# A change to a kernel

A Trainium2 kernel in raw Bass. Each change is traced through the code before it is run; then its result is given, and at the end why.

## The inputs

From the reference program:

~~~python
kernel_name = 'mk_macaron_d2_jaxref_r8_45e3f5'
~~~

The reference program's inputs, by name, type and shape:

~~~text
L0_attn_x: float32 [1, 1024, 256]
L0_attn_Wq: float32 [256, 256]
L0_attn_bq: float32 [256]
L0_attn_Wk: float32 [256, 256]
L0_attn_bk: float32 [256]
L0_attn_Wv: float32 [256, 256]
L0_attn_bv: float32 [256]
L0_attn_Wo: float32 [256, 256]
L0_attn_bo: float32 [256]
L0_ffn_gate_w: float32 [2, 256]
L0_ffn_w_gate: float32 [2, 1024, 256]
L0_ffn_w_up: float32 [2, 1024, 256]
L0_ffn_w_down: float32 [2, 256, 1024]
L1_attn_in_proj_w: float32 [1344, 256]
L1_attn_conv_w: float32 [768, 1, 4]
L1_attn_conv_b: float32 [768]
L1_attn_dt_bias: float32 [64]
L1_attn_A_log: float32 [64]
L1_attn_D: float32 [64]
L1_attn_norm_w: float32 [512]
L1_attn_out_proj_w: float32 [256, 512]
L1_ffn_rw1: float32 [256, 128]
L1_ffn_rw2: float32 [128, 8]
L1_ffn_w1: float32 [8, 256, 1024]
L1_ffn_b1: float32 [8, 1024]
L1_ffn_w2: float32 [8, 1024, 256]
L1_ffn_b2: float32 [8, 256]
~~~

## The kernel

This version passes the check below. Parts that the changes do not touch are left out, as marked.

~~~python
from contextlib import ExitStack
import concourse.bass as bass
from concourse import mybir
F32 = mybir.dt.float32
F16 = mybir.dt.float16
BF16 = mybir.dt.bfloat16
I32 = mybir.dt.int32
U32 = mybir.dt.uint32
ALU = mybir.AluOpType
ACT = mybir.ActivationFunctionType
AX = mybir.AxisListType
P = 128
T = 1024
D = 256
NT = T // P
KD = D // P
FF = 1024
CF = FF // P
E0, E1 = 2, 8
TOP1, TOP2 = 1, 2
NB0 = T * TOP1 // P + E0 - 1
NB1 = T * TOP2 // P + E1 - 1
BANK = 512
# ... lines 24 to 29 left out
        self.sem, self.base = sem, base
# ... lines 31 to 34 left out
        self.eng, self.sem, self.n = eng, sem, 0
# ... lines 36 to 39 left out
class Region:
    def __init__(self, tensor, size):
        self.tensor, self.size, self.at = tensor, size, 0
    def take(self, shape, dt, parts=P):
        n = 1
        for s in shape:
            n *= s
        width = {F32: 4, I32: 4, U32: 4, F16: 2, BF16: 2}[dt]
        size = (n * width + 31) // 32 * 32
        assert self.at + size <= self.size, ("region is full", self.at + size, self.size)
        ap = self.tensor[0:parts, self.at // 4:(self.at + size) // 4]
        if dt != F32:
            ap = ap.bitcast(dt)
        self.at += size
        ap = ap[:, 0:n]
        if len(shape) > 1:
            names = "abcd"[:len(shape)]
            ap = ap.rearrange(f"p ({' '.join(names)}) -> p {' '.join(names)}", **dict(zip(names, shape)))
        return ap
class Ctx:
# ... lines 60 to 62 left out
    def sem(self, name, total):
        if name not in self.sems:
            self.sems[name], self.counted[name] = self.stack.enter_context(self.nc.semaphore(name)), 0
        self.counted[name] += total
        return Count(self.sems[name], self.counted[name] - total)
    def sb(self, name, shape, dt):
        return self.stack.enter_context(self.nc.sbuf_tensor(name, shape, dt))
def layernorm_stage(c, x_done, x_count, XN):
# ... lines 71 to 74 left out
    s_hi = c.sem("ln_hi", NT)
    s_lo = c.sem("ln_lo", NT)
    X, XTh, XTl = c.X, c.XTh, c.XTl
    stats, mv, veps, sd, rstd = c.ln_stats, c.ln_mv, c.ln_veps, c.ln_sd, c.ln_rstd
    def dve(eng):
        link = c.dve_link
        eng.wait_ge(*x_done(x_count))
        for t in range(NT):
            ins = eng.bn_stats(stats[:, t, :], X[:, t, :])
        link(ins)
        for t in range(NT):
            ins = eng.bn_aggr(mv[:, t, :], stats[:, t, :])
        link(ins)
        eng.tensor_scalar(veps[:, :], mv[:, :, 1], EPS, None, ALU.add).then_inc(s_var.sem, 1)
        eng.wait_ge(*s_sd(1))
        link(eng.reciprocal(rstd[:, :], sd[:, :]))
        for t in range(NT):
            eng.tensor_scalar(XN[:, t, :], X[:, t, :], mv[:, t, 0:1], rstd[:, t:t + 1],
                              ALU.subtract, ALU.mult).then_inc(s_xn.sem, 1)
        for t in range(NT):
            eng.wait_ge(*s_hi(t + 1))
            eng.tensor_tensor(XTl[:, :, t * P:(t + 1) * P], pst(t), XTh[:, :, t * P:(t + 1) * P],
                              ALU.subtract).then_inc(s_lo.sem, 1)
    def pst(t):
        return c.bank(6 + t % 2)[:, 0:D].rearrange("p (k t) -> p k t", k=KD)
    def act(eng):
        eng.wait_ge(*s_var(1))
        eng.activation(sd[:, :], veps[:, :], ACT.Sqrt).then_inc(s_sd.sem, 1)
        for t in range(NT):
            eng.wait_ge(*s_tps(t + 1))
            eng.activation(XTh[:, :, t * P:(t + 1) * P], pst(t), ACT.Copy).then_inc(s_hi.sem, 1)
    def pe(eng):
        for t in range(NT):
            eng.wait_ge(*s_xn(t + 1))
            if t >= 2:
                eng.wait_ge(*s_lo(t - 1))
# ... lines 111 to 113 left out
    return dict(dve=dve, act=act, pe=pe, xn=s_xn, hi=s_hi, lo=s_lo)
def split_weights(c, jobs, stage, hi_engine=None, lo_engine=None, after=None):
    chunks = []
    for src, hi, lo in jobs:
        n = src.shape[1]
        w = min(n, stage.shape[2])
        for a in range(0, n, w):
            chunks.append((src, hi, lo, a, min(w, n - a)))
    n = len(chunks)
    s_in = [c.sem(("alone" if hi_engine is None else "split") + f"_in{i}", 16 * ((n + 1 - i) // 2)) for i in range(2)]
    s_hi = c.sem("split_hi", n)
    s_lo = c.sem("split_lo", n)
    def sync(eng):
        for i, (src, hi, lo, a, w) in enumerate(chunks):
            if i < 2 and after is not None:
                eng.wait_ge(*after)
            if i >= 2:
                eng.wait_ge(*s_lo(i - 1))
            eng.dma_start(stage[0:src.shape[0], i % 2, 0:w], src[:, a:a + w]).then_inc(s_in[i % 2].sem, 16)
    def hi_part(eng):
        for i, (src, hi, lo, a, w) in enumerate(chunks):
            eng.wait_ge(*s_in[i % 2](16 * (i // 2 + 1)))
            p = src.shape[0]
            if hi_engine == "act":
                ins = eng.activation(hi[:, a:a + w], stage[0:p, i % 2, 0:w], ACT.Copy)
            else:
                ins = eng.tensor_copy(hi[:, a:a + w], stage[0:p, i % 2, 0:w])
            ins.then_inc(s_hi.sem, 1)
            if hi_engine == lo_engine:
                lo_step(eng, i)
    def lo_step(eng, i):
        src, hi, lo, a, w = chunks[i]
        eng.wait_ge(*s_hi(i + 1))
        eng.tensor_tensor(lo[:, a:a + w], stage[0:src.shape[0], i % 2, 0:w], hi[:, a:a + w],
                          ALU.subtract).then_inc(s_lo.sem, 1)
# ... lines 149 to 151 left out
    def alone(eng, begin, end):
        if after is not None:
            eng.wait_ge(*after)
        for i in range(begin, end + 2):
            if i >= begin + 2:
                eng.wait_ge(*s_in[i % 2](16 * (i // 2)))
                src, hi, lo, a, w = chunks[i - 2]
                eng.tensor_copy(hi[:, a:a + w], stage[0:src.shape[0], i % 2, 0:w]).then_inc(s_hi.sem, 1)
                lo_step(eng, i - 2)
                eng.wait_ge(*s_lo(i - 1))
            if i < end:
                src, hi, lo, a, w = chunks[i]
                eng.dma_start(stage[0:src.shape[0], i % 2, 0:w], src[:, a:a + w]).then_inc(s_in[i % 2].sem, 16)
    if hi_engine is None:
        return dict(alone=alone, done=s_lo, count=len(chunks))
    progs = {"sync": sync, hi_engine: hi_part}
# ... lines 168 to 174 stand in the diff
    NYG = 4
    lg = region.take([NT, E], F32)
    sm = region.take([NT, 4], F32)
    pr = region.take([NT, E], F32)
    ex = region.take([NT, E], F32)
    cand = region.take([NT, E], F32)
    mk = [region.take([NT, E], F32) for _ in range(TOPK)]
    mk16 = [region.take([NT, E], F16) for _ in range(TOPK)]
    wk = region.take([TOPK, NT], F32)
    wkh = region.take([TOPK, NT], F32)
    slotf = region.take([TOPK, NT], F32)
    sloti = region.take([TOPK, NT], U32)
# ... lines 187 to 196 left out
    h = region.take([2, FF], F32)
# ... lines 198 to 201 left out
    if not gated:
# ... lines 203 to 206 left out
        act_e = region.take([TOPK, E], F32)
        coefT = region.take([T], F32, parts=2 * E)
    n = lambda name, total: c.sem("moe_" + name, total)
    s_hid = n("hid", 0 if gated else T // BANK)
    s_hida = n("hida", 0 if gated else T // BANK)
# ... lines 212 to 218 left out
    s_sc = n("sc", 16 * NT * TOPK)
# ... lines 220 to 222 left out
    s_xl = n("xl", NB if gated else 2 * NB)
    s_h1 = n("h1", NB)
    s_a = n("a", NB if gated else 0)
# ... lines 226 to 232 left out
    s_yg = [n(f"yg{i}", 16 * (NT * TOPK // NYG)) for i in range(NYG)]
    s_add = n("add", NT * TOPK)
    s_xd = n("xd", NT)
    s_cf = n("cf", 0 if gated else 1)
    s_cft = n("cft", 0 if gated else 1)
    s_cfc = n("cfc", 0 if gated else T // BANK)
    s_bt = n("bt", 0 if gated else NT)
    s_bts = n("bts", 0 if gated else NT)
    HALVES = T // BANK
    def pe(eng):
        L["pe"](eng)
        for ready in W["router_ready"]:
            eng.wait_ge(*ready)
        if gated:
            eng.wait_ge(*L["lo"](NT))
            for t in range(NT):
                tok = slice(t * P, (t + 1) * P)
                i = 0
                for k in range(KD):
                    for a, b in ((c.XTh, W["gh"]), (c.XTh, W["gl"]), (c.XTl, W["gh"])):
# ... lines 253 to 256 left out
        else:
            for s in range(HALVES):
                eng.wait_ge(*L["lo"]((s + 1) * NT // HALVES))
                tok = slice(s * BANK, (s + 1) * BANK)
                i = 0
                for k in range(KD):
                    for a, b in ((W["r1h"], c.XTh), (W["r1l"], c.XTh), (W["r1h"], c.XTl)):
# ... lines 264 to 266 left out
            for t in range(NT):
                eng.wait_ge(*s_hida(t // (NT // HALVES) + 1))
                ins = eng.matmul(c.bank(5)[:, t * E:(t + 1) * E], hid[:, t * P:(t + 1) * P], W["r2"],
# ... lines 270 to 272 left out
        for t in range(NT):
            out = c.bank(4)[:, t * E:(t + 1) * E]
            todo = [(c.before16, k, t) for k in range(TOPK)] + [(c.ones16, k, u) for u in range(t) for k in range(TOPK)]
            for i, (m, k, u) in enumerate(todo):
                eng.matmul(out, m[:, :], mk16[k][:, u, :], start=(i == 0), stop=(i == len(todo) - 1))
        for k in range(TOPK):
# ... lines 279 to 282 left out
        if not gated:
# ... lines 284 to 289 left out
            W["bias_pe"](eng)
        eng.wait_ge(*s_eb(1))
        def turn_x(b, p):
            eng.wait_ge(*s_xg[p](16 * (b // 2 + 1) if isinstance(b, int) else b * 8 + 16 - 8 * p))
            if not isinstance(b, int) or b > 0:
                eng.wait_ge(*s_xl(b if gated else 2 * b))
# ... lines 296 to 298 left out
        def first(b, p):
            e = eng.value_load(ebi[0:1, bass.ds(b, 1)], min_val=0, max_val=E - 1)
            eng.wait_ge(*s_xl(b + 1 if gated else 2 * b + 2))
            mats = W["first"]
            for m, (wh, wl, row) in enumerate(mats):
                for s in range(FF // BANK):
                    out = c.bank(2 * m + s) if gated else c.bank(2 * p + s)
                    i, last = 0, 3 * KD - 1 + (row is not None)
                    if row is not None:
                        eng.matmul(out, selb[:, p, :], row[:, s * BANK:(s + 1) * BANK], start=True, stop=False)
                        i = 1
                    for k in range(KD):
                        at = bass.ds(e * (KD * FF) + (k * FF + s * BANK), BANK)
                        for a, w in ((xgh, wh), (xgh, wl), (xgl, wh)):
                            ins = eng.matmul(out, a[:, p, k, :], w[:, at], start=(i == 0), stop=(i == last))
# ... lines 314 to 323 left out
        def second(b, p, first_use=False):
# ... lines 325 to 327 left out
            w2h, w2l = W["second"]
            i = 0
            for q in range(2):
                eng.wait_ge(*s_hl(2 * b + q + 1))
                for j in range(half):
                    at = bass.ds(e * (CF * D) + (q * half + j) * D, D)
                    for a, w in ((hTh, w2h), (hTh, w2l), (hTl, w2h)):
                        ins = eng.matmul(c.bank(6)[:, 0:D], a[:, q * half + j, :], w[:, at],
# ... lines 336 to 338 left out
        for ready in W["block_ready"]:
            eng.wait_ge(*ready)
        def step(b, p, first_use=False, x=True):
# ... lines 342 to 345 left out
            second(b, p, first_use)
# ... lines 347 to 357 left out
        second(NB - 1, 0)
        if not gated:
            for t in range(NT):
                if t >= 2:
                    eng.wait_ge(*s_bts(t - 1))
                eng.matmul(c.bank(t % 2)[:, 0:D], coefT[:, t * P:(t + 1) * P], W["cb"], start=True, stop=True)\
                    .then_inc(s_bt.sem, 1)
    assert NB % 2 == 1
    def act(eng):
        L["act"](eng)
        if not gated:
            for s in range(HALVES):
                eng.wait_ge(*s_hid(s + 1))
                eng.activation(hid[:, s * BANK:(s + 1) * BANK], c.bank(s), ACT.Gelu).then_inc(s_hida.sem, 1)
        eng.wait_ge(*s_d(1))
        eng.activation(ex[:, :, :], lg[:, :, :], ACT.Exp).then_inc(s_ex.sem, 1)
        if not gated:
            eng.wait_ge(*s_cft(1))
# ... lines 376 to 381 stand in the diff
        def block_act(b, p):
            eng.wait_ge(*s_h1(b + 1))
            if gated:
                eng.activation(h[:, p, :], c.banks(0, 2), ACT.Silu).then_inc(s_a.sem, 1)
            else:
                eng.activation(h[:, p, :], c.banks(2 * p, 2), ACT.Gelu).then_inc(s_h.sem, 1)
        def block_h(b, p):
            for q in range(2):
                eng.wait_ge(*s_ht(2 * b + q + 1))
                eng.activation(hTh[:, q * 4:q * 4 + 4, :], c.bank(4 + q).rearrange("p (j t) -> p j t", j=4), ACT.Copy)\
                    .then_inc(s_hh.sem, 1)
        def step(b, p, x=True):
            block_h(b, p)
            block_act(b + 1, 1 - p)
            if x:
                block_x(b + 2, p)
        block_x(0, 0)
        block_x(1, 1)
        block_act(0, 0)
        with eng.Fori(0, NB // 2 - 1) as i:
            step(2 * i, 0)
            step(2 * i + 1, 1)
        step(NB - 3, 0)
        step(NB - 2, 1, x=False)
        block_h(NB - 1, 0)
    def dve(eng):
        L["dve"](eng)
        link = c.dve_link
        full3 = lambda ap: ap.unsqueeze(2).to_broadcast([P, NT, E])
        eng.wait_ge(*s_lg(1))
        lgp = c.bank(5)[:, 0:NE].rearrange("p (t e) -> p t e", e=E)
        link(eng.tensor_reduce(sm[:, :, 0], lgp, AX.X, ALU.max))
        eng.tensor_tensor(lg[:, :, :], lgp, full3(sm[:, :, 0]), ALU.subtract).then_inc(s_d.sem, 1)
        eng.wait_ge(*s_ex(1))
        link(eng.tensor_reduce(sm[:, :, 1], ex[:, :, :], AX.X, ALU.add))
        link(eng.reciprocal(sm[:, :, 2], sm[:, :, 1]))
        link(eng.tensor_tensor(pr[:, :, :], ex[:, :, :], full3(sm[:, :, 2]), ALU.mult))
        for k in range(TOPK):
            link(eng.tensor_reduce(wk[:, k, :], pr[:, :, :], AX.X, ALU.max))
            link(eng.tensor_tensor(tmp[:, :, :], pr[:, :, :], full3(wk[:, k, :]), ALU.is_equal))
            link(eng.scalar_tensor_tensor(cand[:, :, :], tmp[:, :, :], -16.0, c.iota_e[E], ALU.mult, ALU.add))
            link(eng.tensor_reduce(sm[:, :, 3], cand[:, :, :], AX.X, ALU.min))
            link(eng.tensor_tensor(mk[k][:, :, :], cand[:, :, :], full3(sm[:, :, 3]), ALU.is_equal))
            if k + 1 < TOPK:
                link(eng.scalar_tensor_tensor(pr[:, :, :], mk[k][:, :, :], -4.0, pr[:, :, :], ALU.mult, ALU.add))
        for k in range(TOPK):
# ... lines 428 to 432 left out
        if TOPK == 2:
# ... lines 434 to 437 left out
        link(eng.tensor_tensor(cmp8[:, :, :], nblk[:, 3, :].unsqueeze(2).to_broadcast([P, E, NT]),
                               c.step128[:, :].unsqueeze(1).to_broadcast([P, E, NT]), ALU.is_gt))
        link(eng.tensor_reduce(nblk[:, 0, :], cmp8[:, :, :], AX.X, ALU.add))
# ... lines 441 to 443 left out
        link(eng.tensor_tensor(nblk[:, 2, :], nblk[:, 1, :], nblk[:, 0, :], ALU.subtract))
        link(eng.tensor_scalar(nblk[:, 2, :], nblk[:, 2, :], float(P), None, ALU.mult))
        link(eng.tensor_tensor(full[:, :, :], c.bank(4)[:, 0:NE].rearrange("p (t e) -> p t e", e=E),
                               nblk[:, 2, :].unsqueeze(1).to_broadcast([P, NT, E]), ALU.add))
        for k in range(TOPK):
            link(eng.tensor_tensor(tmp[:, :, :], mk[k][:, :, :], full[:, :, :], ALU.mult))
            link(eng.tensor_reduce(slotf[:, k, :], tmp[:, :, :], AX.X, ALU.add))
        eng.tensor_copy(sloti[:, :, :], slotf[:, :, :]).then_inc(s_slot.sem, 1)
        link(eng.tensor_tensor(ebc[:, :, :], c.iota_b[:, 0:NB].unsqueeze(2).to_broadcast([P, NB, E]),
                               nblk[:, 1, :].unsqueeze(1).to_broadcast([P, NB, E]), ALU.is_ge))
        link(eng.tensor_reduce(ebf[:, :], ebc[:, :, :], AX.X, ALU.add))
        eng.tensor_scalar(ebi[:, :], ebf[:, :], float(E - 1), None, ALU.min).then_inc(s_eb.sem, 1)
        if not gated:
            link(eng.tensor_scalar(sel[:, :], ebf[0:2 * E, :], float(E - 1), c.row_expert[0:2 * E, :], ALU.min, ALU.is_equal))
            link(eng.tensor_copy(act_e[:, 0, :], cnt))
            link(eng.tensor_scalar(act_e[:, :, :], act_e[:, :, :], 0.5, None, ALU.is_gt))
            for k in range(TOPK):
                link(eng.tensor_scalar(tmp[:, :, :], mk[k][:, :, :], -1.0, 1.0, ALU.mult, ALU.add))
                link(eng.tensor_tensor(tmp[:, :, :], tmp[:, :, :], act_e[:, k, :].unsqueeze(1).to_broadcast([P, NT, E]), ALU.mult))
                for a, m in ((0, tmp), (E, mk[k])):
                    dst = coef[:, :, a:a + E]
                    if k == 0:
                        link(eng.tensor_tensor(dst, m[:, :, :], full3(wk[:, k, :]), ALU.mult))
                    else:
                        link(eng.tensor_tensor(cand[:, :, :], m[:, :, :], full3(wk[:, k, :]), ALU.mult))
# ... lines 469 to 474 stand in the diff
                eng.tensor_copy(selb[:, p, :], sel[:, bass.ds(b, 1)].to_broadcast([2 * E, P])).then_inc(s_xl.sem, 1)
            eng.tensor_tensor(xgl[:, p, :, :], c.bank(7)[:, 0:D].rearrange("p (k t) -> p k t", k=KD), xgh[:, p, :, :],
                              ALU.subtract).then_inc(s_xl.sem, 1)
        def block_gate(b, p):
            if gated:
                eng.wait_ge(*s_a(b + 1))
                eng.tensor_tensor(h[:, p, :], h[:, p, :], c.banks(2, 2), ALU.mult).then_inc(s_h.sem, 1)
        def block_h(b, p):
            for q in range(2):
                eng.wait_ge(*s_hh(2 * b + q + 1))
                eng.tensor_tensor(hTl[:, q * 4:q * 4 + 4, :], c.bank(4 + q).rearrange("p (j t) -> p j t", j=4),
                                  hTh[:, q * 4:q * 4 + 4, :], ALU.subtract).then_inc(s_hl.sem, 1)
# ... lines 487 to 509 left out
        for t in range(NT):
            for k in range(TOPK):
                g = t * TOPK + k
                eng.wait_ge(*s_yg[g % NYG](16 * (g // NYG + 1)))
                eng.scalar_tensor_tensor(c.X[:, t, :], yg[:, g % NYG, :], wkh[:, k, t:t + 1], c.X[:, t, :],
                                         ALU.mult, ALU.add).then_inc(s_add.sem, 1)
                eng.wait_ge(*s_add(g + 1))
            if not gated:
                eng.wait_ge(*s_bt(t + 1))
                eng.scalar_tensor_tensor(c.X[:, t, :], c.bank(t % 2)[:, 0:D], 0.5, c.X[:, t, :], ALU.mult, ALU.add)\
# ... lines 520 to 522 left out
    def pool(eng):
# ... lines 524 to 526 left out
        for t in range(NT):
            for k in range(TOPK):
                eng.indirect_dma_start(c.xg_dram[0:NB * P, :], bass.IndirectOffsetOnAxis(ap=sloti[:, k, t:t + 1], axis=0),
                                       XN[:, t, :], None).then_inc(s_sc.sem, 16)
        if meanwhile is not None:
            meanwhile(eng)
        for p in range(2):
            eng.wait_ge(*s_ys[p](16 * ((NB + 1 - p) // 2)))
        for t in range(NT):
            for k in range(TOPK):
                g = t * TOPK + k
# ... lines 538 to 541 left out
    def sync(eng):
        eng.wait_ge(*s_sc(16 * NT * TOPK))
        def load(b, p, free=True):
            if free:
                eng.wait_ge(*s_xt(b - 1))
            eng.dma_start(xg[:, p, :], c.xg_dram[bass.ds(b * P, P), :]).then_inc(s_xg[p].sem, 16)
        def store(b, p):
            eng.wait_ge(*s_yo(b + 1))
            eng.dma_start(c.yg_dram[bass.ds(b * P, P), :], yo[:, p, :]).then_inc(s_ys[p].sem, 16)
        load(0, 0, False)
        load(1, 1, False)
        load(2, 0)
        with eng.Fori(0, NB // 2 - 1) as i:
            load(2 * i + 3, 1)
            store(2 * i, 0)
            load(2 * i + 4, 0)
            store(2 * i + 1, 1)
        store(NB - 3, 0)
        store(NB - 2, 1)
        store(NB - 1, 0)
    return dict(pe=pe, act=act, dve=dve, pool=pool, sync=sync, done=s_xd, count=NT)
def l1_weights(c, A, stage, w1_split, w2_stored, w1_h, w1_l, w2_h, w2_l, rr_h, rr_l, rw2, brow, cb, region, after):
    b1l = region.take([FF], F16, parts=E1)
    split = split_weights(c, [(A["b1row"], brow[0:E1, :], b1l)], stage, "pool", "pool")
    n = lambda name, total: c.sem("bias_" + name, total)
    s_in = n("in", 16 * 4)
# ... lines 568 to 579 left out
    def sync(eng):
        for w in after:
            eng.wait_ge(*w)
        eng.dma_start(rw2, A["rw2"]).then_inc(s_in.sem, 16)
        eng.dma_start(gb[:, :, :], A["b1col"].rearrange("p (e c) -> p e c", e=E1)).then_inc(s_in.sem, 16)
        eng.dma_start(b2s, A["b2"]).then_inc(s_in.sem, 16)
        eng.dma_start(cb[E1:2 * E1, :], A["b2"]).then_inc(s_in.sem, 16)
        split["sync"](eng)
        for w in w2_stored:
            eng.wait_ge(*w)
        half = w2_h.shape[1] // 2
        for a in (0, half):
            for dst, src in ((w2_h, "w2h_dram"), (w2_l, "w2l_dram")):
                eng.dma_start(dst[:, a:a + half], A[src][:, a:a + half]).then_inc(s_w2.sem, 16)
        eng.wait_ge(*split["done"](1))
        eng.dma_start(brow[E1:2 * E1, :], b1l).then_inc(s_row.sem, 16)
    def bias_act(eng):
        eng.wait_ge(*s_in(64))
        eng.activation(gb[:, :, :], gb[:, :, :], ACT.Gelu).then_inc(s_g.sem, 1)
    def bias_pe(eng):
# ... lines 600 to 602 left out
        for e in range(E1):
            for j in range(CF):
                at = slice(e * CF * D + j * D, e * CF * D + (j + 1) * D)
                for g, w in ((gz_h, w2_h), (gz_h, w2_l), (gz_l, w2_h)):
                    ins = eng.matmul(c.bank(6)[0:E1, 0:D], g[:, e, j, :], w[:, at], start=(i == 0), stop=(i == last))
# ... lines 608 to 610 left out
    def bias_dve(eng):
# ... lines 612 to 618 left out
        for e in range(E1):
            ins = eng.tensor_tensor(diag(gz_l, e), gb[:, e, :], diag(gz_h, e), ALU.subtract)
# ... lines 621 to 623 left out
    stage_ = dict(sync=sync, pool=split["pool"])
    W = dict(r1h=rr_h, r1l=rr_l, r2=rw2, router_ready=[w1_split["done"](1), s_in(64)], first=[(w1_h, w1_l, brow)], second=(w2_h, w2_l),
             block_ready=[w1_split["done"](w1_split["count"]), s_w2(64), s_row(16)], cb=cb,
             bias_pe=bias_pe, bias_act=bias_act, bias_dve=bias_dve)
    return stage_, W
# ... lines 629 to 634 left out
def attention_weights(c, A, region):
    mats, jobs = {}, []
    for m in ("wq", "wk", "wv", "wo"):
        mats[m] = tuple(region.take([KD * D], F16) for _ in range(2))
        jobs.append((A[m], *mats[m]))
    return {m: tuple(x.rearrange("p (k e) -> p k e", k=KD) for x in v) for m, v in mats.items()}, jobs
def attention_stage(c, x_done, x_count, A, region, mats, mats_ready, stage, stage_free, before_heads):
# ... lines 642 to 652 left out
    at = region.at
    qk = {m: tuple(region.take([KD, T], F16) for _ in range(2)) for m in ("wq", "wk")}
    region.at = at
    pt = region.take([RING, BANK], F32)
    ct = region.take([2, T], F32, parts=VW)
    region.at = max(region.at, at + 4 * KD * T * 2)
# ... lines 659 to 663 left out
    zero = region.take([1], F16)
# ... lines 665 to 671 left out
    L = layernorm_stage(c, x_done, x_count, XN)
# ... lines 673 to 707 left out
    def sync(eng):
        eng.wait_ge(*x_done(x_count))
# ... lines 710 to 713 left out
        for j, (m, order) in enumerate((("wq", (0, 0, 1)), ("wk", (0, 1, 0)))):
            for e in range(KD):
                eng.wait_ge(*s_pl(4 * j + 2 * e + 2))
                for g, part in enumerate(order):
# ... lines 718 to 720 left out
        def load(h, p, first_use=False):
            if not first_use:
                eng.wait_ge(*s_st((h - 1) * NP))
            for m, dst in (("wq", qs), ("wk", ks)):
                src = A[m + "_dram"][:, bass.ds(h * DK, DK), :]
                eng.dma_start(dst[0:QK_ROWS, p, :], src).then_inc(s_ld[p].sem, 16)
# ... lines 727 to 731 left out
        def w2_in(h, p):
            eng.dma_start(stage[:, p, :], A["w2"][:, bass.ds(h * W2_CHUNK, W2_CHUNK)]).then_inc(s_wi[p].sem, 16)
        def w2_out(h, p):
            for dst, src in (("w2h_dram", w2h), ("w2l_dram", w2l)):
                eng.dma_start(A[dst][:, bass.ds(h * W2_CHUNK, W2_CHUNK)], src[:, p, :]).then_inc(s_ws[p].sem, 16)
# ... lines 737 to 752 left out
        for e in range(KD):
            eng.dma_start(num[:, e, :], A["num_dram"][e * P:(e + 1) * P, :]).then_inc(s_bk.sem, 16)
            heads = H0 // KD
            eng.dma_start(den[:, e, :], A["den_dram"][e * heads:(e + 1) * heads, :].unsqueeze(1)
                          .to_broadcast([heads, DK, T])).then_inc(s_bk.sem, 16)
    def pe(eng):
        L["pe"](eng)
        eng.wait_ge(*mats_ready)
        for j, (m, e, s) in enumerate(PROJ):
            tok = slice(s * BANK, (s + 1) * BANK)
            eng.wait_ge(*L["lo"]((s + 1) * NT // 2))
            if j >= 2:
                eng.wait_ge(*s_pl(j - 1))
            wh, wl = mats[m]
# ... lines 767 to 866 left out
    def act(eng):
        L["act"](eng)
        eng.wait_ge(*s_c(64))
        for j, (m, e, s) in enumerate(PROJ):
            eng.wait_ge(*s_pj(j + 1))
            b = 0 if m == "wq" else 1
            eng.activation(qk[m][0][:, e, s * BANK:(s + 1) * BANK], c.bank(j % 2), ACT.Identity, bias=bias[:, b, e:e + 1])\
                .then_inc(s_ph.sem, 1)
        def row(h, p):
            eng.wait_ge(*s_mr(h + 1))
            slot = (p + NT) % 2
            eng.activation(qs[MAX_ROW:MAX_ROW + 1, p, :], c.banks(2 * slot, 2)[MAX_ROW:MAX_ROW + 1, :], ACT.Copy)\
                .then_inc(s_mc.sem, 1)
        def head(h, p, first_use=False, last=False):
            for j, (k, a, w) in enumerate(PIECES):
                eng.wait_ge(*s_st(h * NP + j + 1))
                if not first_use or j >= RING:
                    eng.wait_ge(*s_pv(h * NP + j - RING + 1))
                eng.activation(pt[:, j % RING, 0:w], c.bank(4 + j % 2)[:, 0:w], ACT.Exp, scale=DK ** -0.5).then_inc(s_ex.sem, 1)
            if not last:
                row(h + 1, 1 - p)
        row(0, 0)
        head(0, 0, True)
        head(1, 1)
        with eng.Fori(1, H0 // 2 - 1) as i:
            head(2 * i, 0)
            head(2 * i + 1, 1)
        head(H0 - 2, 0)
        head(H0 - 1, 1, last=True)
        for k in range(KD):
            eng.wait_ge(*s_nm(k + 1))
            eng.activation(c.XTh[:, k, :], num[:, k, :], ACT.Copy).then_inc(s_nh.sem, 1)
    def dve(eng):
# ... lines 900 to 915 left out
        for j, (m, e, s) in enumerate(PROJ):
# ... lines 917 to 919 left out
            eng.scalar_tensor_tensor(qk[m][1][:, e, tok], c.bank(j % 2), bias[:, b, e:e + 1], qk[m][0][:, e, tok],
                                     ALU.add, ALU.subtract).then_inc(s_pl.sem, 1)
# ... lines 922 to 925 left out
        def maxima(h, p):
            for u in range(NT):
                slot = (p + u) % 2
                eng.wait_ge(*s_sm(h * NT + u + 1))
                eng.tensor_reduce(mx[:, p, u:u + 1], c.banks(2 * slot, 2)[:, 0:(u + 1) * P], AX.X, ALU.max).then_inc(s_mx.sem, 1)
# ... lines 931 to 954 left out
        for k in range(KD):
            eng.wait_ge(*s_nh(k + 1))
            eng.tensor_tensor(c.XTl[:, k, :], num[:, k, :], c.XTh[:, k, :], ALU.subtract).then_inc(s_nl.sem, 1)
        for t in range(NT):
            eng.wait_ge(*s_o(t + 1))
            eng.tensor_tensor(c.X[:, t, :], c.bank(t % 2)[:, 0:D], c.X[:, t, :], ALU.add).then_inc(s_oa.sem, 1)
            eng.wait_ge(*s_oa(t + 1))
            eng.tensor_tensor(c.X[:, t, :], c.X[:, t, :], bo[:, :], ALU.add).then_inc(s_xd.sem, 1)
    def pool(eng):
# ... lines 964 to 977 left out
        def split_w2(h, p, first_use=False):
# ... lines 979 to 982 left out
            eng.tensor_tensor(w2h[:, p, :], stage[:, p, :], zero32[:, :].to_broadcast([P, W2_CHUNK]), ALU.add).then_inc(s_wh.sem, 1)
            eng.wait_ge(*s_wh(h + 1))
            eng.tensor_tensor(w2l[:, p, :], stage[:, p, :], w2h[:, p, :], ALU.subtract).then_inc(s_wl.sem, 1)
# ... lines 986 to 994 left out
    return dict(pe=pe, act=act, dve=dve, pool=pool, sync=sync, done=s_xd, count=NT,
                w2_stored=[s_ws[p](16 * H0) for p in range(2)])
# ... lines 997 to 1009 left out
    return dict(w2h_dram=(P, E1 * CF * D, F16), w2l_dram=(P, E1 * CF * D, F16), wq_dram=(3, H0 * DK, T, F16), wk_dram=(3, H0 * DK, T, F16), num_dram=(H0 * DK, T, F32), den_dram=(H0, T, F32))
# ... lines 1011 to 1016 left out
def mixer_stage(c, x_done, x_count, A, region, region2, stage, after):
    n = lambda name, total: c.sem("mix_" + name, total)
    take, take2 = region.take, region2.take
    wo_h, wo_l = (take2([INTER // P * D], F16) for _ in range(2))
    wg_h, wg_l = (take2([KD * (INTER + NH)], F16) for _ in range(2))
    at = region2.at
    wx_h, wx_l = (take2([KD * XC], F16) for _ in range(2))
    end = region2.at
    region2.at = at
# ... lines 1026 to 1028 left out
    region2.at = max(end, region2.at)
    at = region2.at
    XN = take2([NT, D], F32)
    region2.at = at
    v = take2([2, T], F32)
    th = take2([2, T], F32)
    region2.at = at
# ... lines 1036 to 1041 left out
    region2.at = at + 4 * 4 * T
# ... lines 1043 to 1121 left out
    def sync(eng):
        for w in after:
            eng.wait_ge(*w)
        eng.wait_ge(*x_done(x_count))
        for dst, name in ((conv[:, :, :], "mix_conv"), (vec[:, :, :], "mix_vec"), (masks[:, :, :], "mix_masks")):
            eng.dma_start(dst, A[name].rearrange("p (a b) -> p a b", a=dst.shape[1])).then_inc(s_c.sem, 16)
        eng.dma_start(low[:, :], A["mix_low"]).then_inc(s_c.sem, 16)
        split["sync"](eng)
        eng.wait_ge(*s_ed(1))
        eng.wait_ge(*s_bl(3))
        eng.wait_ge(*s_tc(8))
        eng.dma_start(normw[:, :], A["mix_norm"]).then_inc(s_nw.sem, 16)
    three = lambda x, w: ((x[0], w[0]), (x[0], w[1]), (x[1], w[0]))
    def pe(eng):
        L["pe"](eng)
        xT = (c.XTh, c.XTl)
        eng.wait_ge(*split["done"](split["count"]))
# ... lines 1139 to 1148 left out
        for ch in range(NX):
            if ch >= 2:
                eng.wait_ge(*s_cv(ch - 1))
            for q in range(T // BANK):
                eng.wait_ge(*L["lo"]((q + 1) * NT // 2))
# ... lines 1154 to 1228 left out
        def gate(t, first):
# ... lines 1230 to 1237 left out
        def tile(t, p, first=False, last=False):
# ... lines 1239 to 1267 left out
    def act(eng):
# ... lines 1269 to 1277 left out
        def turned(ch):
            for q in range(2):
                eng.wait_ge(*s_tp(2 * ch + q + 1))
                src = c.bank(4 + q).rearrange("p (t n) -> p t n", t=4)
                if ch < 4:
                    eng.activation(xt[:, 4 * q:4 * q + 4, ch * P:(ch + 1) * P], src, ACT.Copy).then_inc(s_tc.sem, 1)
# ... lines 1284 to 1294 left out
        for i, ch in enumerate((4, 5)):
            eng.wait_ge(*s_si(ch + 1))
            eng.activation(tiles(2 * i), v[:, ch % 2, :].rearrange("p (t n) -> p t n", t=NT), ACT.Copy).then_inc(s_bh.sem, 1)
# ... lines 1298 to 1308 left out
        def m_hi(t, u, first):
# ... lines 1310 to 1312 left out
            eng.activation(mh[:, u % 2, :, :].rearrange("p h l -> p (h l)"), lx[:, u % 2, :], ACT.Copy).then_inc(s_mh.sem, 1)
        def state(t, k):
            eng.wait_ge(*s_s(2 * t + k + 1))
            eng.activation(Sh[:, :], S[:, :], ACT.Copy).then_inc(s_sh.sem, 1)
        def y_hi(t):
            eng.wait_ge(*s_yt(t + 1))
            eng.activation(yT[:, 0, :, :], c.bank(7).rearrange("p (k t) -> p k t", t=P), ACT.Copy).then_inc(s_yh.sem, 1)
# ... lines 1320 to 1322 left out
        def x_hi(t, p):
            eng.wait_ge(*s_xf(t + 1))
            eng.activation(xhl[:, p, :, 0:HD], xf.rearrange("p (h d) -> p h d", d=HD), ACT.Copy).then_inc(s_xh.sem, 1)
        def tile(t, p, first=False, last=False):
# ... lines 1327 to 1330 left out
            eng.activation(xddh[:, :], xf, ACT.Copy).then_inc(s_xdh.sem, 1)
# ... lines 1332 to 1356 left out
    def dve(eng):
# ... lines 1358 to 1362 left out
        over_t = lambda i: vec[:, i, :].unsqueeze(1).to_broadcast([P, NT, NH])
# ... lines 1364 to 1396 left out
        for i, ch in enumerate((4, 5)):
# ... lines 1398 to 1400 left out
            eng.tensor_tensor(bc[:, :, 2 * i + 1, :], v[:, ch % 2, :].rearrange("p (t n) -> p t n", t=NT), bc[:, :, 2 * i, :],
                              ALU.subtract).then_inc(s_bl.sem, 1)
        eng.wait_ge(*s_bh(3))
        for q in range(2):
            ins = eng.tensor_tensor(bc[:, 4 * q:4 * q + 4, 5, :], c.bank(4 + q).rearrange("p (t n) -> p t n", t=4),
                                    bc[:, 4 * q:4 * q + 4, 4, :], ALU.subtract)
# ... lines 1407 to 1417 left out
        per_head = lambda ap, t: ap[:, bass.ds(t, 1), :].rearrange("p o h -> p (o h)").unsqueeze(2).to_broadcast([P, NH, HD])
        def dt_x(t, p):
# ... lines 1420 to 1422 left out
            eng.tensor_tensor(xhl[:, p, :, HD:], heads(xf), xhl[:, p, :, 0:HD], ALU.subtract).then_inc(s_xl.sem, 1)
        def decay_x(t, first):
# ... lines 1425 to 1429 left out
            eng.tensor_tensor(xddl[:, :], xf, xddh[:, :], ALU.subtract).then_inc(s_xdl.sem, 1)
        def times_g(t, u):
            eng.wait_ge(*s_lx(t * UNITS + u + 1))
            x = lx[:, u % 2, :].rearrange("p (h l) -> p h l", l=Q)
            eng.tensor_tensor(x, x, gm[:, :].unsqueeze(1).to_broadcast([P, HU, Q]), ALU.mult).then_inc(s_m.sem, 1)
        def m_lo(t, u, first):
            eng.wait_ge(*s_mh(t * UNITS + u + 1))
            eng.tensor_tensor(ml[:, u % 2, :, :].rearrange("p h l -> p (h l)"), lx[:, u % 2, :],
                              mh[:, u % 2, :, :].rearrange("p h l -> p (h l)"), ALU.subtract).then_inc(s_ml.sem, 1)
        def state(t, k):
            tot = etot[:, k, bass.ds(t, 1), :].rearrange("p o h -> p (o h)").unsqueeze(2).to_broadcast([P, NH, HD])
# ... lines 1441 to 1445 left out
            eng.tensor_tensor(Sl[:, :], S[:, :], Sh[:, :], ALU.subtract).then_inc(s_sl.sem, 1)
# ... lines 1447 to 1469 left out
        def output(t):
            eng.wait_ge(*s_yh(t + 1))
            eng.tensor_tensor(yT[:, 1, :, :], c.bank(7).rearrange("p (k t) -> p k t", t=P), yT[:, 0, :, :], ALU.subtract)\
                .then_inc(s_yl.sem, 1)
            eng.wait_ge(*s_o(t + 1))
            x = c.X[:, bass.ds(t, 1), :].rearrange("p o d -> p (o d)")
            eng.tensor_tensor(x, x, c.bank(3)[:, 0:D], ALU.add).then_inc(s_xd.sem, 1)
        def g_masked(t):
            eng.wait_ge(*s_g(t + 1))
            for k in range(2):
                rows = slice(k * Q, (k + 1) * Q)
# ... lines 1481 to 1483 left out
        def tile(t, p, first=False, last=False):
# ... lines 1485 to 1520 left out
    def pool(eng):
# ... lines 1522 to 1530 left out
        def tile(t, p, first=False):
# ... lines 1532 to 1535 left out
            for u in range(UNITS):
                if not (first and u < 2):
                    eng.wait_ge(*s_sg(t * UNITS + u - 1))
                x = a[:, bass.ds(t, 1), u * HU:(u + 1) * HU].rearrange("p o h -> p (o h)").unsqueeze(2).to_broadcast([P, HU, Q])
                eng.tensor_tensor(prod[:, u % 2, :].rearrange("p (h l) -> p h l", l=Q), x,
                                  low[:, :].unsqueeze(1).to_broadcast([P, HU, Q]), ALU.mult).then_inc(s_pr.sem, 1)
                if u == 2 and not first:
                    rstd(t - 1)
                if u == 3:
                    x = xt[:, bass.ds(t, 1), :].rearrange("p o (h d) -> p (o h) d", d=HD)
                    eng.wait_ge(*s_xf(t + 1))
                    eng.tensor_tensor(x, x, vec[:, 2, :].unsqueeze(2).to_broadcast([P, NH, HD]), ALU.mult).then_inc(s_xd2.sem, 1)
# ... lines 1548 to 1553 left out
    return dict(pe=pe, act=act, dve=dve, pool=pool, sync=sync, done=s_xd, count=NT)
def mixer_layouts(v):
# ... lines 1556 to 1562 left out
    return dict(
# ... lines 1564 to 1574 left out
W1_FIRST = 14
def program(nc, A, out, stages="fafmsm"):
    with ExitStack() as stack:
# ... lines 1578 to 1581 left out
        c.X = c.sb("X", [P, NT, D], F32)
# ... lines 1583 to 1587 left out
        iota = c.sb("iota", [P, NT * E0 + NT * E1 + 32 + NT + 1], F32)
        a = NT * E0
        b = a + NT * E1
        c.iota_e = {E0: iota[:, 0:a].rearrange("p (t e) -> p t e", e=E0), E1: iota[:, a:b].rearrange("p (t e) -> p t e", e=E1)}
        c.iota_b = iota[:, b:b + 32]
        c.step128 = iota[:, b + 32:b + 32 + NT]
        c.row_expert = iota[:, b + 32 + NT:b + 33 + NT]
        c.ln_stats = c.sb("ln_stats", [P, NT, 6], F32)
        c.ln_mv = c.sb("ln_mv", [P, NT, 2], F32)
        c.ln_veps = c.sb("ln_veps", [P, NT], F32)
        c.ln_sd = c.sb("ln_sd", [P, NT], F32)
        c.ln_rstd = c.sb("ln_rstd", [P, NT], F32)
        stage = c.sb("stage", [P, 2, 1024], F32)
        small = c.sb("small", [P, 512], F32)
        smallr = Region(small, 2048)
        size0 = 4 * 3 * E0 * KD * FF + 2048 + 672
# ... lines 1604 to 1610 stand in the diff
        s_out = c.sem("stored", 16 * NT)
        s_link = c.sem("dve_link", 0)
        c.zeroed = s_zero(16)
        c.xg_dram = A["xg_dram"]
        c.yg_dram = A["yg_dram"]
        r0 = Region(mem0, size0)
        gate_h, gate_l, up_h, up_l, down_h, down_l = (r0.take([E0 * KD * FF], F16) for _ in range(6))
        rg_h, rg_l = (smallr.take([KD, E0], F16) for _ in range(2))
        r1 = Region(mem1, 4 * E1 * KD * FF)
        w1_h, w1_l = (r1.take([E1 * KD * FF], F16) for _ in range(2))
        r2 = Region(mem2, 4 * E1 * CF * D)
# ... lines 1622 to 1638 stand in the diff
        mixer_at = 0
        n_l0, n_l1 = 0, 0
        l1_ready = False
# ... lines 1642 to 1648 stand in the diff
                    keep = Region(mem0, size0)
                    brow = keep.take([FF], F16, parts=2 * E1)
                    cb = keep.take([D], F32, parts=2 * E1)
                    mixer_at = keep.at
                    weights, W1 = l1_weights(c, A, stage, split1, w2_stored, w1_h, w1_l, w2_h, w2_l, rr_h, rr_l, rw2, brow, cb, keep,
                                             [done(count), split1["done"](split1["count"])])
                    progs.append(weights)
                    l1_at = keep.at
                reg = Region(mem0, size0)
                reg.at = l1_at
                st = moe_stage(c, done, count, E1, TOP2, NB1, False, W1, reg)
                W1 = dict(W1, bias_pe=lambda e: None, bias_act=lambda e: None, bias_dve=lambda e: None)
            elif kind == "a":
                st = attention_stage(c, done, count, A, Region(mem2, mats_at), mats, split0["done"](split0["count"]),
                                     stage, split1["done"](split1["count"]),
                                     lambda eng: split1["alone"](eng, W1_FIRST, split1["count"]))
                w2_stored = st["w2_stored"]
            elif kind == "s":
                reg = Region(mem0, size0)
                reg.at = mixer_at
                half = Region(mem2, 4 * E1 * CF * D)
                half.at = half.size // 2
                st = mixer_stage(c, done, count, A, reg, half, stage, [split1["done"](split1["count"])])
            progs.append(st)
            if kind == "s" and l1_ready:
                s_back = c.sem("w2l_back", 16)
                def back(eng, mixed=st["done"](st["count"])):
                    eng.wait_ge(*mixed)
                    eng.dma_start(w2_l, A["w2l_dram"]).then_inc(s_back.sem, 16)
                progs.append(dict(sync=back))
                W1 = dict(W1, block_ready=W1["block_ready"] + [s_back(16)])
            done, count = st["done"], st["count"]
# ... lines 1681 to 1694 stand in the diff
                for t in range(NT):
                    eng.wait_ge(*done(count - NT + t + 1))
                    eng.dma_start(out[t * P:(t + 1) * P, :], c.X[:, t, :]).then_inc(s_out.sem, 16)
                eng.wait_ge(*s_out(16 * NT))
            @block.scalar
            def _(eng):
                for g in progs:
                    if "act" in g:
# ... lines 1703 to 1721 stand in the diff
            @block.gpsimd
            def _(eng):
                for g in progs:
                    if "pool" in g:
                        g["pool"](eng)
def layouts(v):
    import numpy as np
    f = lambda a: np.ascontiguousarray(a, dtype=np.float32) if a.dtype == np.float32 else np.ascontiguousarray(a)
    v = {k: np.asarray(a) for k, a in v.items()}
    io = np.concatenate([np.tile(np.arange(E0), NT), np.tile(np.arange(E1), NT), np.arange(32), np.arange(NT) * P])
    j = np.arange(P)
    d = dict(
        x=v["L0_attn_x"].reshape(T, D),
        gate=v["L0_ffn_gate_w"].reshape(E0, KD, P).transpose(2, 1, 0).reshape(P, KD * E0),
        w_gate=v["L0_ffn_w_gate"].reshape(E0, FF, KD, P).transpose(3, 0, 2, 1).reshape(P, -1),
        w_up=v["L0_ffn_w_up"].reshape(E0, FF, KD, P).transpose(3, 0, 2, 1).reshape(P, -1),
        w_down=v["L0_ffn_w_down"].reshape(E0, D, CF, P).transpose(3, 0, 2, 1).reshape(P, -1),
        rw1=v["L1_ffn_rw1"].reshape(KD, P, P).transpose(1, 0, 2).reshape(P, -1),
        rw2=v["L1_ffn_rw2"],
        w1=v["L1_ffn_w1"].reshape(E1, KD, P, FF).transpose(2, 0, 1, 3).reshape(P, -1),
# ... lines 1742 to 1746 left out
        before=(j[:, None] < j[None, :]).astype(np.float32),
# ... lines 1748 to 1752 left out
def build(nc, arrays, stages="fafmsm"):
    A = {k: nc.dram_tensor(f"in_{k}", a.shape, mybir.dt.from_np(a.dtype), kind="ExternalInput").ap() for k, a in arrays.items()}
    scratch = dict(xg_dram=(NB1 * P, D, F32), yg_dram=(NB1 * P, D, F32), **attention_scratch())
    for k, (*shape, dt) in scratch.items():
        A[k] = nc.dram_tensor(k, tuple(shape), dt, kind="Internal").ap()
# ... lines 1758 to 1767 left out
~~~

## The check

Each version is built for the chip and then run in the instruction-level simulator with its race detector on. The run must end, and the outputs must be finite and agree with the reference within bounds. A version can fail by a data race, a semaphore race, a deadlock, NaN or inf, wrong values, a read of memory that it has not written, or a refusal by the build. The simulator fills memory that was never written with NaN and refuses most reads of bytes that still belong to an earlier tile.

## Change 1, to the kernel above

~~~diff
--- before.py
+++ after.py
@@ -168,7 +168,30 @@
     if hi_engine != lo_engine:
         progs[lo_engine] = lo_part
     return dict(progs, done=s_lo, count=len(chunks))
-def moe_stage(c, x_done, x_count, E, TOPK, NB, gated, W, region, meanwhile=None):
+def first_weights(c, A, raw, router, router_raw, mats):
+    s_in = [c.sem(f"split_in{i}", 16 * 4) for i in range(len(mats))]
+    s_hi = c.sem("split_hi", 1 + len(mats))
+    s_lo = c.sem("split_lo", 1 + len(mats))
+    size = mats[0][1].shape[1]
+    def sync(eng):
+        for i, (src, hi, lo) in enumerate(mats):
+            for j in range(4):
+                at = slice(j * size // 4, (j + 1) * size // 4)
+                eng.dma_start(raw[:, i, at], src[:, at]).then_inc(s_in[i].sem, 16)
+    def router_dve(eng):
+        eng.tensor_copy(router[0], router_raw).then_inc(s_hi.sem, 1)
+        eng.wait_ge(*s_hi(1))
+        eng.tensor_tensor(router[1], router_raw, router[0], ALU.subtract).then_inc(s_lo.sem, 1)
+    def act(eng):
+        for i, (src, hi, lo) in enumerate(mats):
+            eng.wait_ge(*s_in[i](64))
+            eng.activation(hi, raw[:, i, :], ACT.Copy).then_inc(s_hi.sem, 1)
+    def dve(eng):
+        for i, (src, hi, lo) in enumerate(mats):
+            eng.wait_ge(*s_hi(i + 2))
+            eng.tensor_tensor(lo, raw[:, i, :], hi, ALU.subtract).then_inc(s_lo.sem, 1)
+    return dict(sync=sync, router_dve=router_dve, act=act, dve=dve, done=s_lo, count=1 + len(mats))
+def moe_stage(c, x_done, x_count, E, TOPK, NB, gated, W, region, meanwhile=None, weights_act=None, weights_dve=None):
     XN = region.take([NT, D], F32)
     L = layernorm_stage(c, x_done, x_count, XN)
     NE = NT * E
@@ -376,6 +399,8 @@
             for s in range(HALVES):
                 eng.activation(coefT[:, s * BANK:(s + 1) * BANK], c.bank(s)[0:2 * E, :], ACT.Copy).then_inc(s_cfc.sem, 1)
             W["bias_act"](eng)
+        if weights_act is not None:
+            weights_act(eng)
         def block_x(b, p):
             eng.wait_ge(*s_xt(b + 1))
             eng.activation(xgh[:, p, :, :], c.bank(7)[:, 0:D].rearrange("p (k t) -> p k t", k=KD), ACT.Copy).then_inc(s_xh.sem, 1)
@@ -469,6 +494,8 @@
                         link(eng.tensor_tensor(dst, dst, cand[:, :, :], ALU.add))
             eng.sem_inc(s_cf.sem, 1)
             W["bias_dve"](eng)
+        if weights_dve is not None:
+            weights_dve(eng)
         def block_x(b, p):
             eng.wait_ge(*s_xh(b + 1))
             if not gated:
@@ -1604,7 +1631,8 @@
         mem0 = c.sb("mem0", [P, size0 // 4], F32)
         mem1 = c.sb("mem1", [P, E1 * KD * FF], F32)
         mem2 = c.sb("mem2", [P, E1 * CF * D], F32)
-        s_const = c.sem("const", 48)
+        zero = mem1[:, 3 * E0 * KD * FF:3 * E0 * KD * FF + D]
+        s_const = c.sem("const", 64)
         s_x = c.sem("x_loaded", 16 * NT)
         s_zero = c.sem("xg_zeroed", 16)
         s_z = c.sem("zeros_made", 3)
@@ -1622,17 +1650,20 @@
         w2_h, w2_l = (r2.take([E1 * CF * D], F16) for _ in range(2))
         rr_h, rr_l = (smallr.take([KD, P], F16) for _ in range(2))
         rw2 = smallr.take([E1], F32)
+        router_raw = smallr.take([KD * E0], F32)
         flat = lambda ap: ap.rearrange("p a b -> p (a b)")
         mats_r = Region(mem2, 4 * E1 * CF * D)
         mats_r.at = mats_r.size - 4 * KD * D * 4
         mats_at = mats_r.at
         mats, mat_jobs = attention_weights(c, A, mats_r)
-        split0 = split_weights(c, [(A["gate"], rg_h.rearrange("p a b -> p (a b)"), rg_l.rearrange("p a b -> p (a b)")),
-                                         (A["w_gate"], gate_h, gate_l), (A["w_up"], up_h, up_l),
-                                         (A["w_down"], down_h, down_l), *mat_jobs], stage, "act", "dve")
-        progs = [split0]
-        W0 = dict(gh=rg_h, gl=rg_l, router_ready=[split0["done"](1)], first=[(gate_h, gate_l, None), (up_h, up_l, None)],
-                  second=(down_h, down_l), block_ready=[split0["done"](split0["count"] - 4)])
+        flat2 = lambda ap: ap.rearrange("p a b -> p (a b)")
+        raw = mem1[:, 0:3 * E0 * KD * FF].rearrange("p (i n) -> p i n", i=3)
+        first = first_weights(c, A, raw, (flat2(rg_h), flat2(rg_l)), router_raw,
+                              [(A["w_gate"], gate_h, gate_l), (A["w_up"], up_h, up_l), (A["w_down"], down_h, down_l)])
+        split0 = split_weights(c, mat_jobs, stage, "act", "dve", after=first["done"](first["count"]))
+        W0 = dict(gh=rg_h, gl=rg_l, router_ready=[first["done"](1)], first=[(gate_h, gate_l, None), (up_h, up_l, None)],
+                  second=(down_h, down_l), block_ready=[first["done"](first["count"])])
+        progs = [dict(sync=lambda eng: (first["sync"](eng), split0["sync"](eng)))]
         split1 = split_weights(c, [(A["rw1"], flat(rr_h), flat(rr_l)), (A["w1"], w1_h, w1_l)], stage,
                                after=split0["done"](split0["count"]))
         done, count = s_x, 16 * NT
@@ -1642,7 +1673,9 @@
         for n, kind in enumerate(stages):
             if kind == "f":
                 st = moe_stage(c, done, count, E0, TOP1, NB0, True, W0, Region(mem2, mats_at),
-                               (lambda eng: split1["alone"](eng, 0, W1_FIRST)) if n == 0 else None)
+                               (lambda eng: split1["alone"](eng, 0, W1_FIRST)) if n == 0 else None,
+                               (lambda eng: (first["act"](eng), split0["act"](eng))) if n == 0 else None,
+                               (lambda eng: (first["dve"](eng), split0["dve"](eng))) if n == 0 else None)
             elif kind == "m":
                 if not l1_ready:
                     l1_ready = True
@@ -1681,14 +1714,15 @@
         with nc.Block() as block:
             @block.sync
             def _(eng):
-                for t in range(NT):
-                    eng.dma_start(c.X[:, t, :], A["x"][t * P:(t + 1) * P, :]).then_inc(s_x.sem, 16)
+                eng.dma_start(router_raw, A["gate"]).then_inc(s_const.sem, 16)
                 eng.dma_start(c.ident[:, :], A["ident"]).then_inc(s_const.sem, 16)
                 eng.dma_start(iota[:, :], A["iota"]).then_inc(s_const.sem, 16)
                 eng.dma_start(stage[:, 0, 0:P], A["before"]).then_inc(s_const.sem, 16)
+                for t in range(NT):
+                    eng.dma_start(c.X[:, t, :], A["x"][t * P:(t + 1) * P, :]).then_inc(s_x.sem, 16)
                 eng.wait_ge(*s_z(3))
-                zero = mem1[:, 0:NB1 * D].rearrange("p (b d) -> p b d", d=D)
-                eng.dma_start(A["xg_dram"].rearrange("(b p) d -> p b d", p=P), zero).then_inc(s_zero.sem, 16)
+                eng.dma_start(A["xg_dram"].rearrange("(b p) d -> p b d", p=P), zero[:, :].unsqueeze(1).to_broadcast([P, NB1, D]))\
+                    .then_inc(s_zero.sem, 16)
                 for g in progs:
                     if "sync" in g:
                         g["sync"](eng)
@@ -1703,19 +1737,20 @@
                         g["act"](eng)
             @block.vector
             def _(eng):
-                eng.memset(mem1[:, 0:NB1 * D], 0.0).then_inc(s_z.sem, 1)
+                eng.memset(zero[:, :], 0.0).then_inc(s_z.sem, 1)
                 eng.memset(c.ones16[:, :], 1.0).then_inc(s_z.sem, 1)
-                eng.wait_ge(*s_const(48))
+                eng.wait_ge(*s_const(64))
                 eng.tensor_copy(c.before16[:, :], stage[:, 0, 0:P]).then_inc(s_z.sem, 1)
                 eng.wait_ge(*s_z(3))
                 c.dve_link = Chain(eng, s_link.sem)
+                first["router_dve"](eng)
                 for g in progs:
                     if "dve" in g:
                         g["dve"](eng)
             @block.tensor
             def _(eng):
                 eng.wait_ge(*s_z(3))
-                eng.wait_ge(*s_const(48))
+                eng.wait_ge(*s_const(64))
                 for g in progs:
                     if "pe" in g:
                         g["pe"](eng)
~~~

### Trace

1. The hunks in order.
 - `first_weights` is new. It takes `split_in0..2` (64 each), `split_hi` (4) and `split_lo` (4). It has a sync part of 12 DMAs into `raw`, a DVE router part, an ACT part and a DVE part.
 - `moe_stage` gains `weights_act` and `weights_dve`. They are called before the block part of `act` and `dve`.
 - `zero` becomes 256 columns of `mem1`, and `const` goes from 48 to 64.
 - `router_raw` is taken from `smallr`. `raw` is `mem1[:, 0:12288]`. `split0` keeps only the four attention matrices, with `after` set to the end of `first`. `W0` names `first["done"]`, and `progs[0]` has only a sync part.
 - Stage `f` at n=0 passes the two callbacks.
 - The sync prologue loads the gate first and X after the constants. The zero DMA now has a broadcast source.
 - DVE memsets only `zero` and calls `router_dve`. PE waits for const 64.

2. Sizes. `mem1` has 8*2*1024 = 16384 floats per partition. `raw` takes 3*2*2*1024 = 12288 of them, and `zero` takes 12288 to 12543. Both fit and they are disjoint. `.rearrange("p (i n) -> p i n", i=3)` gives n=4096. In `first_weights`, `size` is `mats[0][1].shape[1]` = 4096, so the four slices are 0, 1024, 2048 and 3072, each 1024 wide, and they cover each matrix. `smallr` holds 32+32+512+512+32 = 1120 bytes before the change and 1152 with `router_raw`, against 2048.

3. Zero DMA. The source is `zero[:, :].unsqueeze(1).to_broadcast([P, NB1, D])`, with NB1=23 and D=256. The destination view is p b d with the same shape. The source partition dim stays dim 0, and the repeated dim has step 0. The Trainium skill, on its DMA page, says a source may repeat and only a destination must name each element once. Who writes these bytes first? `eng.memset(zero[:, :], 0.0).then_inc(s_z.sem, 1)`, and sync has `eng.wait_ge(*s_z(3))` before the DMA. The three increments are two memsets and one copy, so 3 needs all of them.

4. Who overwrites `zero` later? `w1_l` is floats 8192 to 16383, so `split1["alone"]` on Pool writes over it. It runs as `meanwhile`, after the scatters. The scatters need a zeroed `xg_dram`, and `c.zeroed = s_zero(16)` exists for that; Pool's first lines (524 to 526) are left out. The dependence is the same kind as before, when the zero source was columns 0 to 5887, inside `w1_h`. The change moves neither the scatters nor `meanwhile`. In addition `alone` waits for split0's end. Do printed lines also order the zero DMA before that? Not by issue order alone, since DMAs complete out of order. That part rests on the left-out lines, and no fault is shown.

5. Constants. Four DMAs increment `const`: gate, ident, iota and before, which makes 64. DVE and PE both wait `s_const(64)`, the full sum, so no partial count is used. `router_raw` is written by `eng.dma_start(router_raw, A["gate"])`; the gate layout is (128, 4) and `router_raw` is [128, 4]. `router_dve` runs after that DVE wait.

6. Router part. `tensor_copy(router[0], router_raw)` takes `split_hi` to 1, `wait_ge(*s_hi(1))` follows, then the subtract takes `split_lo` to 1. This is a same-engine read after write with a semaphore between. Could an ACT increment satisfy `s_hi(1)`? The ACT increments come only after `eng.wait_ge(*s_d(1))` in stage 0. DVE raises `s_d` after `s_lg`, and PE gets there after `router_ready`, i.e. `split_lo` >= 1. So every ACT increment is later than the wait. PE reads `gh` and `gl` behind `first["done"](1)`.

7. `raw` writes and reads. Sync issues 12 DMAs after `s_z(3)`; nothing else has used floats 0 to 12287 of `mem1` so far. `split_in0`, `split_in1` and `split_in2` each get 4*16 = 64. ACT waits `s_in[i](64)`, the full count, for i=0, 1, 2. It raises `split_hi` to 2, 3, 4. DVE waits `s_hi(i + 2)` = 2, 3, 4 and raises `split_lo` to 2, 3, 4. The subtract sees both the DMA data, through ACT's wait, and the ACT output. Operands are [128, 4096] in SBUF, all starting at partition 0.

8. `split0`. The four jobs have 512 columns, w = min(512, 1024) = 512, so n=4. The `split_in` totals are 16*(5//2)=32 and 16*(4//2)=32, on base 64 for both. Bases of `split_hi` and `split_lo` are 4. Chunk 0 is issued after `split_lo` >= 4 and ACT waits `split_in0` >= 80. Could a raw DMA and a stage DMA both be in flight on `split_in0`? Reaching `split_lo` 4 needs ACT past 64 on all three, so no. Chunk 2 waits `s_lo(1)` = 5, then ACT waits 96. Chunk 3 waits 6. The end is `split_lo` = 8. The stage buffer still holds `before` until DVE has copied it, and chunk 0 comes long after through the `split_lo` chain.

9. Deadlock question: sync now blocks in split0's sync part until ACT and DVE reach their callbacks. Does anything before those need sync? ACT reaches `weights_act` after L, `s_d` and `ex`. DVE reaches `weights_dve` after L, the logits in bank 5 and the counts in bank 4. PE for those needs X and the identity, which are loaded earlier, and `split_lo` >= 1. None waits for a block load. During the callbacks, sync finishes chunk 3 (waiting for `split_lo` 6) and goes to `eng.wait_ge(*s_sc(16 * NT * TOPK))` and `load(0, 0, False)`. Pool's scatters need `s_slot`, raised by DVE before its callback. PE then waits for loads and `block_ready` = 4. No cycle.

10. Inside the callbacks: ACT runs first.act and then split0's part; DVE runs the same order. ACT chunk 0 waits for sync, which waits for DVE's third lo, which needs only ACT's third hi, already issued. ACT's hi for chunk i needs `split_in`; DVE follows. It closes for chunk 3 too.

11. Reuse of `mem1`. `alone` waits `split0["done"](4)` = `split_lo` 8. All DVE reads of `raw` are at `split_lo` <= 4, and the ACT reads precede them through `split_hi`. Pool's writes and its DMAs into `stage` are ordered behind. The bases of split1 start at 8 on both semaphores, while ACT and DVE have finished with them.

12. `mem0` and `mem2`. The weight halves go to `mem0`, while stage 0's region is `Region(mem2, mats_at)`. The attention matrices are above `mats_at`. PE in `first` and `second` reads `mem0` after `block_ready`, which is all of `split_lo` 1 to 4. Is that one short? 1 router + 3 matrices = 4, and `down` is the last. The second `f` (n=2) passes None and finds the same values already met.

13. X loads come after the constants, and layernorm waits `x_done(128)`, the full sum. Nothing depends on X preceding the constants. The l1 split later takes `split_in0` with base 96, matching 64+32. The lambdas read `first` and `split0`, neither rebound in the printed code. `zero` is now assigned in `program` and only read in the sync and vector functions.

14. Values: the router split is a rounded fp16 copy and its remainder, as before but on DVE. The weight split has the same form on larger pieces.

15. Weighing. No fault is found. The riskiest new access is the bulk DMA into `raw` in `mem1`, later overwritten by the `w1` split. It is closed by `after=split0["done"](split0["count"])` together with `after=first["done"](first["count"])`. What remains is the unseen wait on `c.zeroed` and one extra semaphore name. The forecast is a pass.

Verdict before the run: it passes the check (chance of passing: 88 in 100).

### Result

The version passed the check. It also gave the right result on a Trainium2 chip.

## Why change 1 passed

A near version failed with a semaphore race:

~~~text
SemaphoreRace: Activation (I-546) waits for semaphore $106 split_in0 >= 64, which can be met by SP (I-66) (incremented it to 16), SP (I-67) (incremented it to 32), SP (I-68) (incremented it to 48), SP (I-69) (incremented it to 64) and also by SP (I-67) (incremented it to 32), SP (I-68) (incremented it to 48), SP (I-69) (incremented it to 64), SP (I-79) (incremented it to 80): on hardware the wait may pass after either.
~~~

From that version to this one:

~~~diff
--- before.py
+++ after.py
@@ -1661,5 +1661,5 @@
         first = first_weights(c, A, raw, (flat2(rg_h), flat2(rg_l)), router_raw,
                               [(A["w_gate"], gate_h, gate_l), (A["w_up"], up_h, up_l), (A["w_down"], down_h, down_l)])
-        split0 = split_weights(c, mat_jobs, stage, "act", "dve", after=s_z(3))
+        split0 = split_weights(c, mat_jobs, stage, "act", "dve", after=first["done"](first["count"]))
         W0 = dict(gh=rg_h, gl=rg_l, router_ready=[first["done"](1)], first=[(gate_h, gate_l, None), (up_h, up_l, None)],
                   second=(down_h, down_l), block_ready=[first["done"](first["count"])])
~~~

The fragile place is the shared semaphore `split_in0`. `first_weights` puts four raw DMAs on it (0 to 64) and ACT waits `s_in[i](64)`. `split0` then takes the same name with base 64, and its chunk 0 DMA adds 16 more.

A completion count does not say which DMA arrived. The Trainium skill's DMA page says that DMAs sharing a semaphore while in flight can fill each other's count.

The line that keeps it right is `after=first["done"](first["count"])`, which is `split_lo` >= 4. DVE reaches 4 only after `split_hi` 4, which ACT raises after passing its 64 waits on all three input semaphores. Only then does sync issue chunk 0, so 64 can be made only by the four raw DMAs, and 80 only by chunk 0 on top of them.

The near version had `after=s_z(3)`, already met before any of these DMAs. Chunk 0's DMA (I-79 in the message) could then be in flight with I-66 to I-69. The message shows 64 met by I-67, I-68, I-69 and I-79 without I-66, so ACT could convert a part of `raw` whose quarter had not landed. Chunk 1 would have stood alike on `split_in1`; the message does not name it, and that is likely, not run. The deciding rule is in the message and on the skill page.

The trace in hindsight. The forecast was right. Step 8 decided it: it asked whether a raw DMA and a stage DMA could both be in flight on `split_in0`, and closed it with `split_lo` >= 4 needing ACT past 64 on all three. Steps 7 and 10 supply the chain from `split_in` through `split_hi` to `split_lo`. Recounted: 4*16 = 64, chunk waits 80 and 96, ends 8 and 8, `smallr` 1152 of 2048 bytes. Step 4 rested on left-out lines 524 to 526 for the wait on `c.zeroed`; the pass settles that doubt for the simulator and the chip run gave the right result. Step 15 named the guarding line, though with the reuse of `mem1` as the riskiest access rather than the shared semaphore.

To carry over. When two loaders take the same semaphore name one after the other, check that the later loader's first DMA is held until every wait on the earlier loader's count has passed, or until the increments that those waits count have all arrived; a wait on some earlier, unrelated event does not do this.
